# A change to a kernel

A Trainium2 kernel in raw Bass. Each change is traced through the code before it is run; then its result is given, and at the end why.

## The inputs

From the reference program:

~~~python
kernel_name = 'mk_gnn_resnorm_d4_gnn_r8_66ef4c'
~~~

The reference program's inputs, by name, type and shape:

~~~text
x: float32 [6250, 128]
src: int32 [100000]
dst: int32 [100000]
edge_type_32: int32 [100000]
edge_weight: float32 [100000]
L0_gnn_W_lin: float32 [128, 128]
L0_gnn_b_lin: float32 [128]
L0_gnn_W_att: float32 [256, 4]
L0_gnn_b_att: float32 [4]
L1_gnn_W1: float32 [128, 128]
L1_gnn_b1: float32 [128]
L1_gnn_W2: float32 [128, 128]
L1_gnn_b2: float32 [128]
L2_gnn_W_r: float32 [32, 128, 128]
L2_gnn_Wq_w: float32 [128, 128]
L2_gnn_Wq_b: float32 [128]
L2_gnn_Wk_w: float32 [384, 128]
L2_gnn_Wk_b: float32 [128]
L2_gnn_rule_emb: float32 [100, 128]
L2_gnn_bias: float32 [128]
L2_gnn_ln_gamma: float32 [128]
L2_gnn_ln_beta: float32 [128]
L2_gnn_rule_ids: int32 [4]
L3_gnn_W: float32 [128, 128]
L3_gnn_a_src: float32 [128]
L3_gnn_a_dst: float32 [128]
L3_gnn_bias: float32 [128]
~~~

## The kernel

This version passes the check below. Parts that the changes do not touch are left out, as marked.

~~~python
from contextlib import ExitStack
import concourse.bass as bass
from concourse import mybir
P = 128
D = 128
N_NODES = 6250
N_EDGES = 100000
HEADS = 4
TYPES = 32
RULES = 4
NB = 50
NP = P * NB
NREAL = N_NODES // NB
NC = 784
EP = P * NC
# ... lines 16 to 18 left out
KRING = 6
STEPS = NC // (2 * U)
PAD_NODE = NP - 1
WIDE = 1024
# ... lines 23 to 31 left out
ROW0 = D + 3 * HEADS
# ... lines 33 to 37 left out
I32 = mybir.dt.int32
AX = mybir.AxisListType.X
class Space:
    def __init__(self, nc, name):
        self.nc, self.name, self.ctx, self.sems = nc, name, ExitStack(), []
# ... lines 43 to 50 left out
    def sb(self, name, shape, dt=F32):
        return self.ctx.enter_context(self.nc.sbuf_tensor(f"{self.name}_{name}", shape, dt))
    def ps(self, name, shape, dt=F32):
        return self.ctx.enter_context(self.nc.psum_tensor(f"{self.name}_{name}", shape, dt))
    def sem(self, name):
        self.sems.append(self.nc.alloc_semaphore(f"{self.name}_{name}"))
        return self.sems[-1]
    def block(self):
        return self.nc.Block()
# ... lines 60 to 64 left out
    eng.nop(nofuse=True)
class Chain:
    def __init__(self, eng, sem):
        self.eng, self.sem, self.n, self.step, self.per, self.k = eng, sem, 0, None, 0, 0
# ... lines 69 to 74 left out
    def add(self, ins):
        ins.then_inc(self.sem, 1)
        if self.step is None:
            self.n += 1
        else:
            self.k += 1
    def value(self, back=0):
        return self.n - back if self.step is None else self.step * self.per + (self.n + self.k - back)
    def until(self, back=0, alone=False):
# ... lines 84 to 91 left out
def bc_last(ap, n):
    return ap.unsqueeze(2).to_broadcast([ap.shape[0], ap.shape[1], n])
# ... lines 94 to 103 left out
    half = block // 2
# ... lines 105 to 126 left out
    def __init__(self, nc, s, g, keys, pay=None):
        self.nc, self.g, self.keys, self.pay = nc, g, keys, pay
        self.turn = [s.ps(f"turn{q}", [P, 4, P]) for q in range(2)]
# ... lines 130 to 189 left out
        for at, (kind, _, _) in enumerate(self.steps):
# ... lines 191 to 216 left out
        half = WIDE // 2
        for at, (kind, _, _) in enumerate(self.steps):
# ... lines 219 to 238 left out
        self.nc, self.g, self.raw, self.turns = nc, g, raw, turns
        self.hi, self.lo = s.sb(name + "hib", [P, NC], BF16), s.sb(name + "lob", [P, NC], BF16)
# ... lines 241 to 279 left out
def sort_by_source(nc, g, a, wide, keys, rows, sjn, raw, count_src, count_dst, src_s, at_dst):
    W8 = D + 2 * HEADS
    groups = [list(range(b, min(b + 3, NB))) for b in range(0, NB, 3)]
    with Space(nc, "sa") as s:
# ... lines 284 to 286 left out
        tmp = s.sb("tmp", [P, WIDE], I32)
        bits = s.sb("bits", [P, 8], I32)
        back = s.sb("back", [P, NC], I32)
# ... lines 290 to 294 left out
        net = Network(nc, s, g, keys)
        cleared, zeroed, counted = s.sem("cleared"), s.sem("zeroed"), s.sem("counted")
        fkey = s.sb("fkey", [P, NC])
        hi, lo = s.sb("hi", [P, NC]), s.sb("lo", [P, NC])
        tallies = [Tally(nc, s, g, name, raw[:, k], net.turns) for k, name in enumerate(("s", "t"))]
        ready, io, vs, filled = s.sem("ready"), s.sem("io"), s.sem("vs"), s.sem("filled")
        edges, plain, nodes, weights, other, padded = (s.sem(n) for n in ("edges", "plain", "nodes", "weights", "other", "padded"))
        set_up, w_ready, b_ready, scored = s.sem("setup"), s.sem("wready"), s.sem("bready"), s.sem("scored")
        tpd, xt, pmd, taken, compact = (s.sem(n) for n in ("tpd", "xt", "pmd", "taken", "compact"))
# ... lines 304 to 306 left out
        with s.block() as block:
# ... lines 308 to 419 left out
            def _(sp):
# ... lines 421 to 452 left out
                sp.dma_start(by_nodes(g.scores0), sjn).then_inc(sjs, 16)
                sp.dma_start(by_nodes(g.scores_i), rows[:, :, D:D + HEADS]).then_inc(sis, 16)
                sp.wait_ge(net.ranked, net.per * net.stages - net.late)
                sp.dma_start(g.sorted_a.rearrange("(p j) -> p j", j=WIDE), keys[net.result][0:ROWS, :].bitcast(I32)).then_inc(kept, 16)
                sp.wait_ge(kept, 16)
                sp.dma_start(back[:], g.sorted_a.rearrange("(p j) -> p j", j=NC)).then_inc(fetched, 16)
# ... lines 459 to 462 left out
                sp.wait_ge(filled, 16 * sum(-(-NC * n // (U * QROW)) for _, n in zs))
def spread_terms(nc, table, order, rows, k, sent):
# ... lines 465 to 472 stand in the diff
        net = Network(nc, s, g, keys, pay)
        vs, ready, kept, fetched, filled = (s.sem(n) for n in ("vs", "ready", "kept", "fetched", "filled"))
        fkey = s.sb("fkey", [P, NC])
        hi, lo = s.sb("hi", [P, NC]), s.sb("lo", [P, NC])
        off = s.ps("off", [P, 2])
        pos = [Positions(nc, s, g, f"p{k}", counts[k], starts[k], off[:, k:k + 1]) for k in range(2)]
# ... lines 479 to 486 stand in the diff
                nc.gpsimd.iota(nid_i[:], pattern=[[1, NB]], base=EP, channel_multiplier=NB).then_inc(numbered, 1)
                run.first_term(pool)
                fetch_columns(nc, g, at_dst, sj, got, 0)
                pool.wait_ge(placed, 1)
                spread_terms(nc, g.spread_s, orders[0], rows, 0, sent[0])
# ... lines 492 to 497 stand in the diff
                chain = Chain(eng, vs)
# ... lines 499 to 502 left out
                v.memset(g.src[:, NC:], 0.0).then_inc(ready, 1)
# ... lines 504 to 517 left out
                net.on_vector(eng, place)
                eng.wait_ge(fetched, 16 * 2)
                chain(v.tensor_scalar(part, back, (1 << MID) - 1, None, ALU.bitwise_and))
                chain(v.tensor_copy(g.src[:, 0:NC], part))
                chain(v.tensor_scalar(part, back, MID, TYPES - 1, ALU.logical_shift_right, ALU.bitwise_and))
                chain(v.tensor_copy(g.type[:], part))
# ... lines 524 to 542 stand in the diff
                run.on_scalar(act, 0)
# ... lines 544 to 549 stand in the diff
                sp.dma_start(g.prefix[EP:EP + 1, :], g.zero[0:1, 0:D]).then_inc(rowed, 16)
                sp.dma_start(g.prefix[EP + 1:, :].rearrange("(p c) f -> p (c f)", c=STRANDS), g.zero[:, 0:STRANDS * D]).then_inc(rowed, 16)
                sp.dma_start(g.prefix3[EP:EP + 1, :], nothing[:]).then_inc(rowed, 16)
                sp.dma_start(g.prefix3[EP + 1:, :], g.zero[:, 0:W3]).then_inc(rowed, 16)
                sp.dma_start(g.stats[EP:EP + 1, :], g.zero[0:1, 0:8]).then_inc(rowed, 16)
                sp.dma_start(g.stats[EP + 1:, :], g.zero[:, 0:8]).then_inc(rowed, 16)
                flat = g.spread_q[0:EP, :].rearrange("(p j) w -> p (j w)", j=NC)
                for i in range(NC // U):
# ... lines 558 to 563 stand in the diff
                sp.dma_start(g.sorted_w.rearrange("(p j) -> p j", j=WIDE), pay[net.result][0:ROWS, :]).then_inc(kept, 16)
                sp.wait_ge(kept, 16 * 2)
                sp.dma_start(back, g.sorted_d.rearrange("(p j) -> p j", j=NC)).then_inc(fetched, 16)
# ... lines 567 to 569 left out
                sp.wait_ge(fetched, 16 * 2)
                stats = g.stats[0:EP].rearrange("(p j) w -> p j w", j=NC)
# ... lines 572 to 578 stand in the diff
        self.full = s.sb(name + "full", [P, P])
        self.some = s.sb(name + "some", [P, NB])
        self.lead_i = s.sb(name + "leadi", [P, 1], I32)
        if by_strand:
            self.strand_i = s.sb(name + "strandi", [P, STRANDS], I32)
            self.strand_full = s.sb(name + "strandfull", [P, STRANDS * P])
        self.end_i = s.sb(name + "endi", [P, NB], I32)
        self.start_i = s.sb(name + "starti", [P, NB], I32)
WIDTH, RING, ACCS = 16, 6, 2
BATCHES = [(lo, lo + WIDTH) for lo in range(0, NC - WIDTH, WIDTH)] + [(NC - WIDTH, NC - WIDTH // 2), (NC - WIDTH // 2, NC)]
class Aside:
# ... lines 590 to 593 left out
    def on_vector(self, eng, chain, k):
        pass
    def on_scalar(self, act, k):
        pass
    def on_pool(self, pool, k):
        pass
    def on_tensor(self, pe, k):
        pass
def halved(hot):
    return [hot[:, 0:NB // 2], hot[:, NB // 2:NB]]
class Picks:
    def __init__(self, nc, s, g, nodes, hot, columns):
        self.nc, self.g, self.nodes, self.hot, self.columns = nc, g, nodes, hot, columns
# ... lines 607 to 622 left out
        for i, (lo, hi) in enumerate(self.parts):
# ... lines 624 to 642 left out
        for i, (lo, hi) in enumerate(self.parts):
# ... lines 644 to 649 left out
    def on_scalar(self, act, k, slot, weighed):
# ... lines 651 to 653 left out
        if k >= RING:
            act.wait_ge(weighed, k - RING + 1)
        self.nc.scalar.copy(slot, self.found[:]).then_inc(self.placed, 1)
# ... lines 657 to 663 stand in the diff
        aside.psum(s)
        ys, us, es, weighed, summed = s.sem("ys"), s.sem("us"), s.sem("es"), s.sem("weighed"), s.sem("summed")
        indexed = s.sem("indexed")
        got = [s.sem(f"got{r}") for r in range(RING)]
        stored = [s.sem(f"sto{r}") for r in range(ACCS)]
# ... lines 669 to 676 left out
        with s.block() as block:
# ... lines 678 to 706 left out
            def _(pe):
                for k in range(len(BATCHES)):
                    picks.on_tensor(pe, k)
                    aside.on_tensor(pe, k)
# ... lines 711 to 728 left out
            def _(sp):
# ... lines 730 to 733 left out
                for r in range(ACCS):
                    sp.wait_ge(stored[r], 16 * len(range(r, len(BATCHES), ACCS)))
class Online3:
    wide = D + 2
    def __init__(self, sd, ends):
        self.sd, self.ends = sd, ends
    def end(self, last):
        self.v.tensor_copy(self.ends, last[:, D:D + 2])
    def __call__(self, nc, s, us, es, weighed, order, rows, msg, acc):
        self.nc, self.us, self.es, self.acc = nc, us, es, acc
        self.rows, self.msg, self.v, self.order, self.weighed = rows, msg, nc.vector, order, weighed
        self.gap = s.sb("gap", [P, NC])
# ... lines 746 to 762 stand in the diff
        chain(v.tensor_tensor_scan(most, gap, e, self.most[:, lo:lo + 1], ALU.add, ALU.max))
        chain.add(v.tensor_tensor(d[:, 1], e, most, ALU.subtract))
# ... lines 765 to 777 stand in the diff
TURNS = [(lo, lo + ABREAST) for lo in range(0, STRIDE - ABREAST, ABREAST)] + [(STRIDE - ABREAST, STRIDE - ABREAST // 2), (STRIDE - ABREAST // 2, STRIDE)]
def strands(ap, lo, hi):
# ... lines 780 to 784 left out
def sum_strands(nc, name, g, order, table, prefix, width, weigh, aside, spot=None):
    with Space(nc, name) as s:
        rows = s.sb("rows", [P, RING, WIDTH, width])
        msg = s.sb("msg", [P, WIDTH, D])
        acc = s.sb("acc", [P, ACCS, WIDTH, D])
        keep, kept = s.ps("keep", [P, STRIDE, STRANDS]), s.ps("kept", [P, STRANDS, D])
        idx = s.sb("idx", [P, NC], I32)
        aside.psum(s)
        ys, us, es, weighed, summed = s.sem("ys"), s.sem("us"), s.sem("es"), s.sem("weighed"), s.sem("summed")
        indexed = s.sem("indexed")
        got = [s.sem(f"got{r}") for r in range(RING)]
        stored = [s.sem(f"sto{r}") for r in range(ACCS)]
        w = weigh(nc, s, us, es, weighed, rows, msg)
        full = sum(hi - lo == ABREAST for lo, hi in TURNS)
# ... lines 799 to 840 left out
            def _(pe):
                for k in range(len(TURNS)):
                    if picks:
                        picks.on_tensor(pe, k)
                    aside.on_tensor(pe, k)
# ... lines 846 to 878 left out
    def on_scalar(self, act, k, n):
        pass
    def __init__(self, weight):
        self.weight = weight
    def __call__(self, nc, s, us, es, weighed, rows, msg):
        self.rows, self.msg, self.v, self.weighed = rows, msg, nc.vector, weighed
# ... lines 885 to 890 left out
        rows, msg = by_strand(self.rows[:, k % RING, 0:n, 0:D]), by_strand(self.msg[:, 0:n])
        factor, half = self.factors[:, lo:hi].rearrange("p j c -> p c j"), STRANDS // 2
# ... lines 893 to 896 left out
class Attended0(Weighed):
    def __init__(self, sj):
        self.sj = sj
    def __call__(self, nc, s, us, es, weighed, rows, msg):
        self.nc, self.us, self.es = nc, us, es
        self.a = s.sb("a", [P, 2, WIDTH, HEADS])
        self.b = s.sb("b", [P, 2, WIDTH, HEADS])
        self.share = s.ps("share", [P, 2, WIDTH, HEADS])
        self.rows, self.msg, self.v, self.weighed = rows, msg, nc.vector, weighed
        return self
    def weigh(self, eng, chain, k, lo, hi):
        n = STRANDS * (hi - lo)
        v, a, b, rows, half = self.v, self.a[:, k % 2, 0:n], self.b[:, k % 2, 0:n], self.rows[:, k % RING, 0:n], n // 2
        sj = self.sj.rearrange("p w (c j) -> p c j w", c=STRANDS)[:, :, lo:hi]
# ... lines 911 to 913 left out
        eng.wait_ge(self.es, k + 1)
        share = self.share[:, k % 2, 0:n]
# ... lines 916 to 919 left out
        chain.add(weigh(slice(0, half)))
        weigh(slice(half, n)).then_inc(self.weighed, 1)
        chain.until()
        eng.wait_ge(self.weighed, k + 1)
    def on_scalar(self, eng, k, n):
# ... lines 925 to 934 stand in the diff
        v.tensor_reduce(self.full[:], strands(keep, 0, STRIDE), AX, ALU.min).then_inc(self.gone, 1)
        for c in range(STRANDS):
            lo, hi = c * STRIDE, (c + 1) * STRIDE
            chain.add(v.memset(run[:, lo:lo + 1], float(lo)))
            chain.add(v.tensor_tensor_scan(run[:, lo + 1:hi], keep[:, lo + 1:hi], keep[:, lo + 1:hi], 1.0, ALU.mult, ALU.min))
# ... lines 940 to 949 left out
    def on_tensor(self, pe):
        pe.wait_ge(self.gone, 1)
        for c in range(STRANDS):
            mm = self.nc.tensor.matmul(self.ps[:, :, c], self.full[:, c:c + 1].to_broadcast([P, P]), self.g.ident[:], start=True, stop=True)
        mm.then_inc(self.spread, 1)
# ... lines 955 to 959 left out
            def _(sp):
                for dst, src in pairs:
                    sp.dma_start(dst, src).then_inc(ld, 16)
                sp.wait_ge(ld, 16 * len(pairs))
# ... lines 964 to 969 left out
def by_nodes(table):
    return table.rearrange("(p b) w -> p b w", b=NB)
GROUP = 4
GROUPS = [list(range(b, min(b + GROUP, NB))) for b in range(0, NB, GROUP)]
# ... lines 974 to 976 left out
def span(group):
    return slice(group[0], group[-1] + 1)
class Completion:
    def __init__(self, nc, s, g, order, prefix, width, ps):
        self.nc, self.g, self.order, self.prefix = nc, g, order, prefix
        self.ps, self.row, self.shifted = ps, s.sb("leadrow", [P, width]), s.sb("shifted", [P, P])
        self.turned, self.moved, self.back = s.sem("cturned"), s.sem("cmoved"), s.sem("cback")
        self.lead, self.fixed, self.sent, self.cleared = s.sem("clead"), s.sem("cfixed"), s.sem("csent"), s.sem("ccleared")
    def on_pool(self, pool):
        where = self.order.lead_i
        self.nc.gpsimd.indirect_dma_start(out=self.row[:], out_offset=None, in_=self.prefix,
                                          in_offset=bass.IndirectOffsetOnAxis(ap=where[:, 0:1], axis=0)).then_inc(self.lead, 16)
        pool.wait_ge(self.fixed, 1)
        self.nc.gpsimd.indirect_dma_start(out=self.prefix, out_offset=bass.IndirectOffsetOnAxis(ap=where[:, 0:1], axis=0),
                                          in_=self.row[:], in_offset=None).then_inc(self.sent, 16)
        pool.wait_ge(self.sent, 16)
    def on_tensor(self, pe):
        self.nc.tensor.transpose(self.ps[:, 0], self.g.tail[:, 0], self.g.ident[:]).then_inc(self.turned, 1)
        pe.wait_ge(self.moved, 1)
        self.nc.tensor.transpose(self.ps[:, 1], self.shifted[:], self.g.ident[:]).then_inc(self.back, 1)
# ... lines 997 to 1006 left out
    def __init__(self, nc, s, g, order, prefix, ps, back):
        self.nc, self.g, self.order, self.prefix = nc, g, order, prefix
        self.ps, self.back, self.row, self.shifted = ps, back, s.sb("leadrow", [P, STRANDS, D]), s.sb("shifted", [P, P, STRANDS])
        self.turned, self.moved, self.returned = s.sem("cturned"), s.sem("cmoved"), s.sem("cback")
        self.lead, self.fixed, self.sent, self.cleared = s.sem("clead"), s.sem("cfixed"), s.sem("csent"), s.sem("ccleared")
# ... lines 1012 to 1023 left out
        ps = self.ps.rearrange("p u q -> p (u q)").rearrange("p (q c) -> p q c", c=STRANDS)
# ... lines 1025 to 1033 left out
        shifted, ps = self.shifted[:].rearrange("p q c -> p (q c)"), self.ps.rearrange("p u q -> p (u q)")
# ... lines 1035 to 1044 left out
    def __init__(self, nc, s, g, name):
        self.nc, self.g = nc, g
        self.m, self.r = s.sb(name + "m", [P, NB]), s.sb(name + "r", [P, NB])
        self.sq = s.sb(name + "sq", [P, GROUP, D])
        self.asked, self.squared, self.rooted = s.sem(name + "asked"), s.sem(name + "squared"), s.sem(name + "rooted")
# ... lines 1050 to 1064 left out
    def on_scalar(self, act, k, y):
        self.square(act, k, y)
        self.root(act, k, k)
    def apply(self, eng, chain, k, out, y, done, root=None):
# ... lines 1069 to 1074 left out
    for k, group in enumerate(GROUPS):
# ... lines 1076 to 1079 left out
    def __init__(self, nc, s, g, rows, some):
        self.nc, self.g, self.xl, self.some = nc, g, rows[:, :, 0:D], some
        self.none, self.part = s.sb("none", [P, NB]), s.sb("xlpart", [P, GROUP, D])
# ... lines 1083 to 1096 left out
        vs, normed, stored = s.sem("vs"), s.sem("normed"), s.sem("stored")
        got = [s.sem(f"got{k}") for k in range(len(GROUPS))]
        with s.block() as block:
            @block.gpsimd
            def _(pool):
                done.on_pool(pool)
                fetch_groups(nc, g.prefix, O.dst, agg, got)
            @block.tensor
            def _(pe):
                done.on_tensor(pe)
# ... lines 1107 to 1121 left out
            def _(act):
                for k, group in enumerate(GROUPS):
                    norm.on_scalar(act, k, agg[:, span(group)])
            @block.sync
            def _(sp):
                for group in GROUPS:
                    sp.wait_ge(normed, group[-1] + 1)
                    sp.dma_start(by_nodes(g.table1)[:, span(group)], g.x[:, span(group)]).then_inc(stored, 16)
                sp.wait_ge(stored, 16 * len(GROUPS))
# ... lines 1131 to 1136 left out
        self.ids, self.rows = s.sb("ids", [RULES, 1], I32), s.sb("rows", [RULES, D])
# ... lines 1138 to 1140 left out
        self.ld, self.got, self.avg, self.m1, self.a1, self.m2, self.a2, self.m3 = (
            s.sem(n) for n in ("ld", "tgot", "avg", "m1", "a1", "m2", "a2", "m3"))
    def psum(self, s):
        bank, n = s.ps("p", [P, 2 * P + 3 * (TYPES + RULES)]), TYPES + RULES
# ... lines 1145 to 1157 left out
        for dst, src in loads:
            act.dma_start(dst, src).then_inc(self.ld, 16)
    def on_pool(self, pool, k):
        if k == 20:
            pool.wait_ge(self.ld, self.loads)
            self.nc.gpsimd.indirect_dma_start(out=self.rows[:], out_offset=None, in_=self.a["L2_gnn_rule_emb"],
                                              in_offset=bass.IndirectOffsetOnAxis(ap=self.ids[:, 0:1], axis=0)).then_inc(self.got, 16)
# ... lines 1165 to 1204 left out
        ph, py = s.ps("ph", [P, GROUP, P]), s.ps("py", [P, GROUP, P])
# ... lines 1206 to 1209 left out
        vs, added, turned, took, hidden, rectified = (s.sem(m) for m in ("vs", "added", "turned", "took", "hidden", "rectified"))
        out, read, normed, turned2, took2, scored = (s.sem(m) for m in ("out", "read", "normed", "turned2", "took2", "scored"))
        q_ready, k_ready, stored, sent = s.sem("qready"), s.sem("kready"), s.sem("stored"), s.sem("sent")
        got = [s.sem(f"got{k}") for k in range(n)]
# ... lines 1214 to 1274 left out
                def add(i):
                    b = span(GROUPS[i])
                    eng.wait_ge(got[i], 16 * len(GROUPS[i]))
                    v.tensor_tensor(agg[:, b], agg[:, b], g.x[:, b], ALU.add).then_inc(added, 1)
# ... lines 1279 to 1347 left out
    def __init__(self, nc, s, g, a):
        self.nc, self.g, self.a = nc, g, a
        self.w, self.wT, self.att = s.sb("w", [P, W3]), s.sb("wT", [P, D]), s.sb("att", [P, 2])
        self.bias2, self.gamma, self.beta, self.bias3 = (s.sb(n, [P, D]) for n in ("bias2", "gamma", "beta", "bias3"))
        self.ld, self.m1, self.a1, self.m2 = (s.sem(n) for n in ("ld", "m1", "a1", "m2"))
        self.loads = 16 * 7
# ... lines 1354 to 1362 left out
        for dst, src in loads:
# ... lines 1364 to 1385 left out
        wide, init, first = s.sb("wide", [P, NC, 2]), s.sb("init", [P, W3]), s.sb("first", [P, 1], I32)
# ... lines 1387 to 1390 left out
        vs, scaled, normed, turned, took, scored, ready = (s.sem(m) for m in ("vs", "scaled", "normed", "turned", "took", "scored", "ready"))
# ... lines 1392 to 1482 left out
    def __init__(self, nc, s, g, order, prefix, ends, ps, rows_ps):
        super().__init__(nc, s, g, order, prefix, W3, ps)
        self.ends, self.rows_ps = ends, rows_ps
        self.pre, self.carry = s.sb("pre", [P, 6, P]), s.sb("carry", [P, 4, P])
        self.top, self.f = s.sb("ctop", [P, 4]), s.sb("cf", [P, 4])
        self.asked, self.made, self.asked2, self.made2, self.vs = (s.sem(n) for n in ("casked", "cmade", "casked2", "cmade2", "cvs"))
# ... lines 1489 to 1497 left out
    def on_scalar(self, act):
        act.wait_ge(self.asked, 1)
        self.nc.scalar.activation(self.pre[:, 4:6], self.pre[:, 2:4], ACT.Exp).then_inc(self.made, 1)
        act.wait_ge(self.asked2, 1)
        self.nc.scalar.activation(self.f[:, 0:2], self.top[:, 2:4], ACT.Exp).then_inc(self.made2, 1)
# ... lines 1503 to 1539 left out
    def __init__(self, nc, s, hn):
        self.nc, self.hn, self.own = nc, hn, s.sb("own", [P, NB])
    def on_vector(self, eng, chain, k):
        if k == 20:
            v, own = self.nc.vector, self.own[:]
            chain(v.tensor_tensor(own, self.hn[:, :, D], self.hn[:, :, D + 1], ALU.add))
            chain(v.scalar_tensor_tensor(own, own, 0.2, own, ALU.mult, ALU.max))
# ... lines 1547 to 1557 left out
            def _(pool):
                done.on_pool(pool)
                fetch_groups(nc, g.prefix3, O.dst, agg, got)
            @block.tensor
            def _(pe):
                done.on_tensor(pe)
# ... lines 1564 to 1624 left out
class Positions:
    def __init__(self, nc, s, g, name, count, start, off):
        self.nc, self.g, self.count, self.start, self.off = nc, g, count, start, off
        self.upto = s.sb(name + "upto", [P, NB])
        self.tot, self.offd = s.sem(name + "tot"), s.sem(name + "offd")
    def on_vector(self, eng, chain):
# ... lines 1631 to 1635 left out
        chain(v.tensor_scalar(self.start, self.upto[:], self.off, None, ALU.add))
    def on_tensor(self, pe):
# ... lines 1638 to 1647 stand in the diff
        v.tensor_copy(self.edge[:, 0:1], key[:, NC - 1:NC]).then_inc(self.a1, 1)
        chain(v.memset(self.row[:], -1.0))
        chain.add(v.tensor_tensor(keep[:, 1:NC], key[:, 1:NC], key[:, 0:NC - 1], ALU.is_equal))
# ... lines 1651 to 1654 left out
        v.tensor_reduce(self.edge[:, 1:2], keep[:], AX, ALU.min).then_inc(self.a3, 1)
        eng.wait_ge(self.m3, 1)
        chain(v.tensor_copy(self.order.full[:], self.ps[:, 1]))
    def on_tensor(self, pe):
# ... lines 1659 to 1683 left out
def row_leads(nc, s, name, g, o, run):
    v = nc.vector
    lead = s.sb(name + "lead", [P, 2])
# ... lines 1687 to 1696 left out
FETCHED = [0, 264, 528, NC]
CHUNKS = list(zip(FETCHED, FETCHED[1:]))
LOOKED = NC - FETCHED[2]
QUAD, PAIR, MASKS = 4, 2, 8
def fetch_columns(nc, g, at_dst, sj, got, c):
    for j in range(FETCHED[c], FETCHED[c + 1]):
# ... lines 1703 to 1715 stand in the diff
        v.tensor_copy(self.first[:], self.src_s[:, 0:1]).then_inc(self.named, 1)
    def first_term(self, pool):
        pool.wait_ge(self.named, 1)
        self.nc.gpsimd.indirect_dma_start(out=self.init[:], out_offset=None, in_=self.g.scores_i,
                                          in_offset=bass.IndirectOffsetOnAxis(ap=self.first[:, 0:1], axis=0)).then_inc(self.started, 16)
    def prepare(self, chain):
        v, both = self.nc.vector, self.both
# ... lines 1723 to 1725 left out
    def terms(self, eng, chain):
        eng.wait_ge(self.loaded, 16)
# ... lines 1728 to 1750 left out
    def on_scalar(self, act, c):
        lo, hi = CHUNKS[c]
        act.wait_ge(self.asked, c + 1)
        x = self.x[:, :, 0:hi - lo].rearrange("p t j w -> p t (j w)")
        self.nc.scalar.activation(x, x, ACT.Exp).then_inc(self.made, 1)
class LookUp:
# ... lines 1757 to 1809 left out
    def on_vector(self, eng):
        v = self.nc.vector
        eng.wait_ge(self.dug, 2)
        for m in range(self.pairs + 1):
            r, at = m * PAIR // MASKS, m * PAIR % MASKS
            if m < self.pairs:
                if at == 0:
                    if r >= 2:
                        eng.wait_ge(self.picked, (r - 1) * MASKS // PAIR)
                    v.tensor_tensor(self.mask[:, r % 2], bc_mid(self.g.iota[:, 0:NB], MASKS),
                                    bc_last(self.lo[:, r * MASKS:(r + 1) * MASKS], NB), ALU.is_equal).then_inc(self.masked, 1)
# ... lines 1821 to 1827 left out
            if m:
                eng.wait_ge(self.picked, m)
                j = FETCHED[2] + PAIR * (m - 1)
# ... lines 1831 to 1842 stand in the diff
    def on_pool(self, pool):
        where = self.order.lead_i
        self.nc.gpsimd.indirect_dma_start(out=self.row[:], out_offset=None, in_=self.g.stats,
                                          in_offset=bass.IndirectOffsetOnAxis(ap=where[:, 0:1], axis=0)).then_inc(self.lead, 16)
        pool.wait_ge(self.fixed, 1)
        self.nc.gpsimd.indirect_dma_start(out=self.g.stats, out_offset=bass.IndirectOffsetOnAxis(ap=where[:, 0:1], axis=0),
                                          in_=self.row[:], in_offset=None).then_inc(self.sent, 16)
        pool.wait_ge(self.sent, 16)
    def on_tensor(self, pe):
# ... lines 1852 to 1859 left out
    def on_scalar(self, act):
        act.wait_ge(self.asked, 1)
        self.nc.scalar.activation(self.pre[:, 4:6], self.pre[:, 2:4], ACT.Exp).then_inc(self.made, 1)
        act.wait_ge(self.asked2, 1)
        self.nc.scalar.activation(self.f[:], self.f[:], ACT.Exp).then_inc(self.made2, 1)
    def before(self, chain):
        v, pre, carry = self.nc.vector, self.pre, self.carry
        v.memset(carry[:, 0], 0.0)
        v.memset(carry[:, 1], -BIG)
        v.tensor_scalar(self.b4[:], self.order.keep[:, 0:1].to_broadcast([P, HEADS]), BIG, -BIG, ALU.mult, ALU.add)
        chain(v.tensor_scalar(pre[:, 0], self.order.full[0:HEADS, :], BIG, -BIG, ALU.mult, ALU.add))
    def on_vector(self, eng, chain):
# ... lines 1872 to 1882 left out
        v.tensor_tensor_scan(carry[:, 0, 1:P], pre[:, 5, 0:P - 1], run[:, 0:P - 1], 0.0, ALU.mult, ALU.add).then_inc(self.moved, 1)
        eng.wait_ge(self.returned, 1)
        eng.wait_ge(self.lead, 16)
# ... lines 1886 to 1889 left out
        eng.wait_ge(self.made2, 1)
        chain(v.tensor_tensor(top[:, 0], self.back[:, 0], f[:, HEADS:8], ALU.mult))
# ... lines 1892 to 1959 stand in the diff
def layer0(nc, g, O, rows, sj_d, spare):
# ... lines 1961 to 1967 stand in the diff
        self.one, self.two = one, two
    def psum(self, s):
# ... lines 1970 to 1973 left out
    def on_vector(self, eng, chain, k):
        self.one.on_vector(eng, chain, k)
        self.two.on_vector(eng, chain, k)
    def on_scalar(self, act, k):
        self.one.on_scalar(act, k)
        self.two.on_scalar(act, k)
    def on_pool(self, pool, k):
        self.one.on_pool(pool, k)
        self.two.on_pool(pool, k)
    def on_tensor(self, pe, k):
        self.one.on_tensor(pe, k)
        self.two.on_tensor(pe, k)
# ... lines 1986 to 2076 left out
    def on_scalar(self, act, k):
        if k:
            return
        for r in range(RULES):
            act.wait_ge(self.asked, r + 1)
            self.nc.scalar.activation(self.ex[:, r], self.ex[:, r], ACT.Exp).then_inc(self.made, 1)
# ... lines 2083 to 2243 left out
def kernel_body(nc, a, out, layers=4):
    with Space(nc, "g") as s:
# ... lines 2246 to 2260 left out
        g.src, g.dst = s.sb("src", [P, NC + 16]), s.sb("dst", [P, NC + 16])
        g.type, g.weight = s.sb("type", [P, NC]), s.sb("weight", [P, NC])
        O.dst = Order(s, "do", True)
        with Space(nc, "first") as f:
            rows, sjn, sj = f.sb("rows", [P, NB, ROW0]), f.sb("sjn", [P, NB, HEADS]), f.sb("sj", [P, NC, HEADS])
# ... lines 2266 to 2272 stand in the diff
                g.zero, g.steps = q.sb("zero", [P, U * QROW]), q.sb("steps", [P, P, TALLY], BF16)
                wide = q.sb("wide", [P, 4, WIDE], I32)
                keys = [q.sb(f"key{h}", [P, WIDE]) for h in range(2)]
                pay = [wide[:, 3, :].bitcast(F32), q.sb("pay1", [P, WIDE])]
# ... lines 2277 to 2287 stand in the diff
        'L2_gnn_Wk_b', 'L2_gnn_rule_emb', 'L2_gnn_bias', 'L2_gnn_ln_gamma', 'L2_gnn_ln_beta', 'L2_gnn_rule_ids',
        'L3_gnn_W', 'L3_gnn_a_src', 'L3_gnn_a_dst', 'L3_gnn_bias']
# ... lines 2290 to 2305 left out
~~~

## The check

Each version is built for the chip and then run in the instruction-level simulator with its race detector on. The run must end, and the outputs must be finite and agree with the reference within bounds. A version can fail by a data race, a semaphore race, a deadlock, NaN or inf, wrong values, a read of memory that it has not written, or a refusal by the build. The simulator fills memory that was never written with NaN and refuses most reads of bytes that still belong to an earlier tile.

## Change 1, to the kernel above

~~~diff
--- before.py
+++ after.py
@@ -465,8 +465,10 @@
     for b in range(NB):
         nc.gpsimd.indirect_dma_start(out=table, out_offset=bass.IndirectOffsetOnAxis(ap=order.start_i[:, b:b + 1], axis=0),
                                      in_=rows[:, b, D + k * HEADS:D + (k + 1) * HEADS], in_offset=None).then_inc(sent, 16)
-def sort_by_target(nc, g, a, wide, keys, pay, counts, starts, at_dst, sjn, sj, got, rows, orders, sent, raw, src_s, ends):
+def sort_by_target(nc, g, a, wide, keys, pay, counts, starts, at_dst, sjn, sj, got, rows, orders, sent, raw, src_s, sj_d):
+    n = len(GROUPS)
     with Space(nc, "sd") as s:
+        ends = s.sb("ends", [P, 8])
         tmp = s.sb("tmp", [P, WIDE], I32)
         back, part = raw[:, 0], raw[:, 1]
         nothing, rowed = s.sb("nothing", [1, W3]), s.sem("rowed")
@@ -479,8 +481,16 @@
         nid_i, nid = s.sb("nidi", [P, NB], I32), s.sb("nid", [P, NB])
         look = LookUp(nc, s, g, net, at_dst, sjn, sj, fkey[:], hi[:], lo[:], tmp[:].bitcast(F32))
         numbered, placed = s.sem("numbered"), s.sem("placed")
-        run = Running(nc, s, g, orders[0], sj, got, src_s, ends, wide[:, 0:3].rearrange("p k j -> p (k j)").bitcast(F32), keys[0][:, 0:NC])
-        leads = row_leads(nc, s, "e0", g, orders[0], keys[1][:, 0:NC - 1])
+        run = Running(nc, s, g, orders[0], sj, got, src_s, wide[:, 0:3].rearrange("p k j -> p (k j)").bitcast(F32), keys[0][:, 0:NC])
+        leads = [row_leads(nc, s, f"e{k}", g, orders[k], keys[1][:, 0:NC - 1]) for k in range(2)]
+        bank = [net.turn[h][:].rearrange("p u q -> p (u q)") for h in range(2)]
+        carry = CarryStats(nc, s, g, orders[0], ends, bank[0], pay[1][:])
+        marks = Marks(nc, s, g, "md", g.dst, orders[1], run.marks.ps, run.marks.nbr)
+        strand_ends = StrandEnds(nc, s, g, orders[1], keys[0][:, 0:NC], bank[1])
+        nodes = tmp[:, 0:NB * 8].bitcast(F32).rearrange("p (b w) -> p b w", w=8)
+        first, init = s.sb("firstd", [P, 1], I32), s.sb("initd", [P, HEADS])
+        named, started, loaded, ready, tabled, half = (s.sem("n" + m) for m in ("named", "started", "loaded", "ready", "tabled", "half"))
+        taken = [s.sem(f"taken{k}") for k in range(n)]
         with s.block() as block:
             @block.gpsimd
             def _(pool):
@@ -492,6 +502,15 @@
                 fetch_columns(nc, g, at_dst, sj, got, 1)
                 pool.wait_ge(placed, 2)
                 spread_terms(nc, g.spread_0, orders[1], rows, 1, sent[1])
+                pool.wait_ge(run.stored, 16 * len(CHUNKS))
+                carry.on_pool(pool)
+                for k, group in enumerate(GROUPS):
+                    for b in group:
+                        nc.gpsimd.indirect_dma_start(out=nodes[:, b, :], out_offset=None, in_=g.stats,
+                                                     in_offset=bass.IndirectOffsetOnAxis(ap=orders[0].end_i[:, b:b + 1], axis=0)).then_inc(taken[k], 16)
+                pool.wait_ge(named, 1)
+                nc.gpsimd.indirect_dma_start(out=init[:], out_offset=None, in_=g.scores0,
+                                             in_offset=bass.IndirectOffsetOnAxis(ap=first[:, 0:1], axis=0)).then_inc(started, 16)
             @block.vector
             def _(eng):
                 v = nc.vector
@@ -524,19 +543,39 @@
                 chain(v.tensor_scalar(part, back, HIGH, None, ALU.logical_shift_right))
                 v.tensor_scalar(g.dst[:, 0:NC], part, -float(KEY0), None, ALU.add)
                 run.marks.on_vector(eng, chain)
-                leads(chain)
+                leads[0](chain)
                 run.prepare(chain)
+                carry.before(chain)
                 run.terms(eng, chain)
                 run.chunk(eng, chain, 0)
                 look.on_vector(eng)
                 run.chunk(eng, chain, 1)
                 run.chunk(eng, chain, 2)
-                v.tensor_copy(ends, run.both[:, NC]).then_inc(run.ended, 1)
+                v.tensor_copy(ends[:], run.both[:, NC]).then_inc(run.ended, 1)
+                v.tensor_copy(first[:], g.dst[:, 0:1]).then_inc(named, 1)
+                carry.on_vector(eng, chain)
+                marks.on_vector(eng, chain)
+                leads[1](chain)
+                strand_ends.on_vector(eng, chain)
+                for k, group in enumerate(GROUPS):
+                    b = span(group)
+                    eng.wait_ge(taken[k], 16 * len(group))
+                    chain.add(v.tensor_copy(rows[:, b, D + HEADS:D + 2 * HEADS], nodes[:, b, HEADS:8]))
+                    chain(v.tensor_scalar(nodes[:, b, 0:HEADS], nodes[:, b, 0:HEADS], 1e-16, None, ALU.add))
+                    v.reciprocal(rows[:, b, D + 2 * HEADS:ROW0], nodes[:, b, 0:HEADS]).then_inc(ready, 1)
+                eng.wait_ge(loaded, 16)
+                eng.wait_ge(started, 16)
+                for w in range(HEADS):
+                    chain.add(v.tensor_tensor_scan(sj_d[:, w, :], orders[1].keep[:], run.si[:, :, w], init[:, w:w + 1], ALU.mult, ALU.add))
             @block.tensor
             def _(pe):
                 net.on_tensor(pe, lambda t: pos[t].on_tensor(pe) if t < 2 else None)
                 run.marks.on_tensor(pe)
                 look.on_tensor(pe)
+                pe.wait_ge(run.ended, 1)
+                carry.on_tensor(pe)
+                marks.on_tensor(pe)
+                strand_ends.on_tensor(pe)
             @block.scalar
             def _(act):
                 net.on_scalar(act)
@@ -544,6 +583,7 @@
                 look.on_scalar(act)
                 run.on_scalar(act, 1)
                 run.on_scalar(act, 2)
+                carry.on_scalar(act)
             @block.sync
             def _(sp):
                 sp.wait_ge(ready, 1)
@@ -558,6 +598,7 @@
                     sp.dma_start(flat[:, i * U * QROW:(i + 1) * U * QROW], g.zero[:]).then_inc(filled, 16)
                 sp.wait_ge(sent[0], 16 * NB)
                 sp.dma_start(run.si[:], g.spread_s[0:EP, :].rearrange("(p j) w -> p j w", j=NC)).then_inc(run.loaded, 16)
+                sp.dma_start(by_nodes(g.table0)[:, :, 0:D + HEADS], rows[:, :, 0:D + HEADS]).then_inc(half, 16)
                 sp.wait_ge(net.ranked, net.per * net.stages - net.late)
                 sp.dma_start(g.sorted_d.rearrange("(p j) -> p j", j=WIDE), keys[net.result][0:ROWS, :].bitcast(I32)).then_inc(kept, 16)
                 sp.wait_ge(net.ranked, net.per * net.stages)
@@ -572,7 +613,14 @@
                 for c, (lo, hi) in enumerate(CHUNKS):
                     sp.wait_ge(run.scanned, HEADS * (c + 1))
                     sp.dma_start(stats[:, lo:hi], run.both[:, 1 + lo:1 + hi]).then_inc(run.stored, 16)
-                sp.wait_ge(run.stored, 16 * len(CHUNKS))
+                sp.wait_ge(sent[1], 16 * NB)
+                sp.dma_start(run.si[:], g.spread_0[0:EP, :].rearrange("(p j) w -> p j w", j=NC)).then_inc(loaded, 16)
+                for k, group in enumerate(GROUPS):
+                    b = span(group)
+                    sp.wait_ge(ready, k + 1)
+                    sp.dma_start(by_nodes(g.table0)[:, b, D + HEADS:ROW0], rows[:, b, D + HEADS:ROW0]).then_inc(tabled, 16)
+                sp.wait_ge(half, 16)
+                sp.wait_ge(tabled, 16 * n)
 class Order:
     def __init__(self, s, name, by_strand=False):
         self.keep = s.sb(name + "keep", [P, NC])
@@ -657,7 +705,7 @@
 def sum_messages(nc, name, g, order, table, prefix, width, weigh, aside, spot):
     with Space(nc, name) as s:
         rows = s.sb("rows", [P, RING, WIDTH, width])
-        msg = s.sb("msg", [P, WIDTH, D])
+        msg = s.ps("msg", [P, WIDTH, D])
         wide = weigh.wide
         acc = s.sb("acc", [P, ACCS, WIDTH, wide])
         idx = s.sb("idx", [P, NC], I32)
@@ -746,17 +794,17 @@
         self.most = s.sb("most", [P, NC + 1])
         self.e, self.old = s.sb("e", [P, WIDTH]), s.sb("old", [P, WIDTH])
         self.d = s.sb("d", [P, 2, 2, WIDTH])
-        self.x = s.sb("xx", [P, 2, 2, WIDTH])
+        self.x, self.share = s.sb("xx", [P, 2, WIDTH]), s.ps("share", [P, 2, WIDTH])
         return self
     def start(self, chain):
         v = self.v
         chain.add(v.memset(self.most[:, 0:1], -BIG))
         chain(v.tensor_scalar(self.gap[:], self.order.keep[:], BIG, -BIG, ALU.mult, ALU.add))
     def factor(self, k, lo, u):
-        return self.x[:, k % 2, 0, u:u + 1]
+        return self.x[:, k % 2, u:u + 1]
     def weigh(self, eng, chain, k, lo, hi, before):
         n, h = hi - lo, k % 2
-        v, e, old, d, x = self.v, self.e[:, 0:n], self.old[:, 0:n], self.d[:, h, :, 0:n], self.x[:, h, :, 0:n]
+        v, e, old, d, x, share = self.v, self.e[:, 0:n], self.old[:, 0:n], self.d[:, h, :, 0:n], self.x[:, h, 0:n], self.share[:, h, 0:n]
         rows, out, gap, most = self.rows[:, k % RING, 0:n], self.acc[:, k % ACCS, 0:n], self.gap[:, lo:hi], self.most[:, 1 + lo:1 + hi]
         chain(v.tensor_tensor(e, rows[:, :, D], self.sd[:, lo:hi], ALU.add))
         chain(v.scalar_tensor_tensor(e, e, 0.2, e, ALU.mult, ALU.max))
@@ -765,13 +813,14 @@
         chain(v.tensor_tensor(old, gap, self.most[:, lo:hi], ALU.add))
         v.tensor_tensor(d[:, 0], old, most, ALU.subtract).then_inc(self.us, 1)
         chain.add(v.tensor_copy(out[:, :, D], most))
-        eng.wait_ge(self.es, k + 1)
-        v.tensor_tensor(self.msg[:, 0:n], rows[:, :, 0:D], bc_last(x[:, 1], D), ALU.mult).then_inc(self.weighed, 1)
-        chain.add(v.tensor_tensor_scan(out[:, :, D + 1], x[:, 0], x[:, 1], before[:, D + 1:D + 2], ALU.mult, ALU.add))
+        eng.wait_ge(self.es, 2 * (k + 1))
+        v.tensor_tensor(self.msg[:, 0:n], rows[:, :, 0:D], bc_last(share, D), ALU.mult).then_inc(self.weighed, 1)
+        chain.add(v.tensor_tensor_scan(out[:, :, D + 1], x, share, before[:, D + 1:D + 2], ALU.mult, ALU.add))
         eng.wait_ge(self.weighed, k + 1)
     def on_scalar(self, eng, k, n):
         eng.wait_ge(self.us, k + 1)
-        self.nc.scalar.activation(self.x[:, k % 2, :, 0:n], self.d[:, k % 2, :, 0:n], ACT.Exp).then_inc(self.es, 1)
+        self.nc.scalar.activation(self.share[:, k % 2, 0:n], self.d[:, k % 2, 1, 0:n], ACT.Exp).then_inc(self.es, 1)
+        self.nc.scalar.activation(self.x[:, k % 2, 0:n], self.d[:, k % 2, 0, 0:n], ACT.Exp).then_inc(self.es, 1)
 STRANDS = 4
 STRIDE = NC // STRANDS
 ABREAST = WIDTH // STRANDS
@@ -925,10 +974,10 @@
         eng.wait_ge(self.us, k + 1)
         self.nc.scalar.activation(self.b[:, k % 2, 0:n], self.a[:, k % 2, 0:n], ACT.Exp).then_inc(self.es, 1)
 class StrandEnds:
-    def __init__(self, nc, s, g, order):
+    def __init__(self, nc, s, g, order, run, bank):
         self.nc, self.g, self.order = nc, g, order
-        self.run, self.lead, self.own = s.sb("srun", [P, NC]), s.sb("slead", [P, STRANDS]), s.sb("sown", [P, STRANDS])
-        self.full, self.ps = s.sb("sfull", [P, STRANDS]), s.ps("sps", [P, P, STRANDS])
+        self.run, self.lead, self.own = run, s.sb("slead", [P, STRANDS]), s.sb("sown", [P, STRANDS])
+        self.full, self.ps = s.sb("sfull", [P, STRANDS]), bank.rearrange("p (q c) -> p q c", c=STRANDS)
         self.gone, self.spread = s.sem("sgone"), s.sem("sspread")
     def on_vector(self, eng, chain):
         v, g, keep, run, lead, own = self.nc.vector, self.g, self.order.keep[:], self.run, self.lead, self.own
@@ -1638,10 +1687,10 @@
         pe.wait_ge(self.tot, 1)
         self.nc.tensor.matmul(self.off, self.g.after[:], self.upto[:, NB - 1:NB], start=True, stop=True).then_inc(self.offd, 1)
 class Marks:
-    def __init__(self, nc, s, g, name, key, order):
+    def __init__(self, nc, s, g, name, key, order, ps, nbr):
         self.nc, self.g, self.key, self.order = nc, g, key, order
         self.edge, self.row = s.sb(name + "edge", [P, 2]), s.sb(name + "row", [1, P])
-        self.ps, self.nbr = s.ps(name + "ps", [P, 2, P]), s.ps(name + "nbr", [P, 1])
+        self.ps, self.nbr = ps, nbr
         self.a1, self.a2, self.a3, self.m1, self.m2, self.m3 = (s.sem(name + n) for n in ("a1", "a2", "a3", "m1", "m2", "m3"))
     def on_vector(self, eng, chain):
         v, key, keep = self.nc.vector, self.key, self.order.keep
@@ -1703,13 +1752,13 @@
         nc.gpsimd.indirect_dma_start(out=sj[:, j, :], out_offset=None, in_=g.scores0,
                                      in_offset=bass.IndirectOffsetOnAxis(ap=at_dst[:, j:j + 1], axis=0)).then_inc(got[c], 16)
 class Running:
-    def __init__(self, nc, s, g, so, sj, got, src_s, ends, spare, gap):
-        self.nc, self.g, self.so, self.sj, self.got, self.src_s, self.ends = nc, g, so, sj, got, src_s, ends
+    def __init__(self, nc, s, g, so, sj, got, src_s, spare, gap):
+        self.nc, self.g, self.so, self.sj, self.got, self.src_s = nc, g, so, sj, got, src_s
         self.si, self.both, self.gap = s.sb("si", [P, NC, HEADS]), s.sb("both", [P, NC + 1, 8]), gap
         most = max(hi - lo for lo, hi in CHUNKS)
         self.x = spare[:, 0:2 * most * HEADS].rearrange("p (t j w) -> p t j w", t=2, w=HEADS)
         self.first, self.init = s.sb("first", [P, 1], I32), s.sb("init", [P, HEADS])
-        self.marks = Marks(nc, s, g, "ms", src_s, so)
+        self.marks = Marks(nc, s, g, "ms", src_s, so, s.ps("msps", [P, 2, P]), s.ps("msnbr", [P, 1]))
         self.named, self.started, self.loaded, self.asked, self.made, self.scanned, self.stored, self.ended = (
             s.sem("r" + n) for n in ("named", "started", "loaded", "asked", "made", "scanned", "stored", "ended"))
     def name(self, v):
@@ -1831,12 +1880,11 @@
                 v.tensor_reduce(self.sj[:, j:j + PAIR, :], self.prod[:, (m - 1) % 2].rearrange("p c l h -> p c h l"), AX, ALU.add).then_inc(self.kept, 1)
         eng.wait_ge(self.kept, self.pairs)
 class CarryStats:
-    def __init__(self, nc, s, g, order, ends):
+    def __init__(self, nc, s, g, order, ends, bank, spare):
         self.nc, self.g, self.order, self.ends = nc, g, order, ends
-        bank = s.ps("cbank", [P, 2 * (P + HEADS)])
         self.ps = bank[0:HEADS, 0:2 * P].rearrange("p (t q) -> p t q", t=2)
-        self.back = bank[:, 2 * P:].rearrange("p (t w) -> p t w", t=2)
-        self.pre, self.carry = s.sb("cpre", [HEADS, 6, P]), s.sb("ccarry", [HEADS, 2, P])
+        self.back = bank[:, 2 * P:2 * (P + HEADS)].rearrange("p (t w) -> p t w", t=2)
+        self.pre, self.carry = (spare[0:HEADS, lo * P:hi * P].rearrange("p (k q) -> p k q", q=P) for lo, hi in ((0, 6), (6, 8)))
         self.row, self.b4, self.top, self.f = s.sb("crow", [P, 8]), s.sb("cb4", [P, HEADS]), s.sb("ctop", [P, 2, HEADS]), s.sb("cf", [P, 8])
         self.turned, self.asked, self.made, self.moved, self.returned = (s.sem("c" + n) for n in ("turned", "asked", "made", "moved", "returned"))
         self.asked2, self.made2, self.lead, self.fixed, self.sent = (s.sem("c" + n) for n in ("asked2", "made2", "lead", "fixed", "sent"))
@@ -1892,68 +1940,6 @@
         chain(v.tensor_tensor(row[:, 0:HEADS], row[:, 0:HEADS], f[:, 0:HEADS], ALU.mult))
         chain(v.tensor_tensor(row[:, 0:HEADS], row[:, 0:HEADS], top[:, 0], ALU.add))
         v.tensor_copy(row[:, HEADS:8], top[:, 1]).then_inc(self.fixed, 1)
-def source_softmax(nc, g, O, rows, so, sent, sj_d, ends):
-    n = len(GROUPS)
-    with Space(nc, "st") as s:
-        wide0, run = s.sb("wide0", [P, NC, HEADS]), s.sb("run", [P, NC - 1])
-        first, init = s.sb("first", [P, 1], I32), s.sb("init", [P, HEADS])
-        nodes = s.sb("nodes", [P, NB, 8])
-        marks = Marks(nc, s, g, "md", g.dst, O.dst)
-        carry = CarryStats(nc, s, g, so, ends)
-        strand_ends = StrandEnds(nc, s, g, O.dst)
-        leads = row_leads(nc, s, "e1", g, O.dst, run[:])
-        vs, named, loaded, started, ready, tabled, half = (s.sem(m) for m in ("vs", "named", "loaded", "started", "ready", "tabled", "half"))
-        taken = [s.sem(f"taken{k}") for k in range(n)]
-        with s.block() as block:
-            @block.gpsimd
-            def _(pool):
-                carry.on_pool(pool)
-                for k, group in enumerate(GROUPS):
-                    for b in group:
-                        nc.gpsimd.indirect_dma_start(out=nodes[:, b, :], out_offset=None, in_=g.stats,
-                                                     in_offset=bass.IndirectOffsetOnAxis(ap=so.end_i[:, b:b + 1], axis=0)).then_inc(taken[k], 16)
-                pool.wait_ge(named, 1)
-                nc.gpsimd.indirect_dma_start(out=init[:], out_offset=None, in_=g.scores0,
-                                             in_offset=bass.IndirectOffsetOnAxis(ap=first[:, 0:1], axis=0)).then_inc(started, 16)
-            @block.tensor
-            def _(pe):
-                carry.on_tensor(pe)
-                marks.on_tensor(pe)
-                strand_ends.on_tensor(pe)
-            @block.vector
-            def _(eng):
-                v = nc.vector
-                chain = Chain(eng, vs)
-                v.tensor_copy(first[:], g.dst[:, 0:1]).then_inc(named, 1)
-                carry.before(chain)
-                carry.on_vector(eng, chain)
-                marks.on_vector(eng, chain)
-                leads(chain)
-                strand_ends.on_vector(eng, chain)
-                for k, group in enumerate(GROUPS):
-                    b = span(group)
-                    eng.wait_ge(taken[k], 16 * len(group))
-                    chain.add(v.tensor_copy(rows[:, b, D + HEADS:D + 2 * HEADS], nodes[:, b, HEADS:8]))
-                    chain(v.tensor_scalar(nodes[:, b, 0:HEADS], nodes[:, b, 0:HEADS], 1e-16, None, ALU.add))
-                    v.reciprocal(rows[:, b, D + 2 * HEADS:ROW0], nodes[:, b, 0:HEADS]).then_inc(ready, 1)
-                eng.wait_ge(loaded, 16)
-                eng.wait_ge(started, 16)
-                for w in range(HEADS):
-                    chain.add(v.tensor_tensor_scan(sj_d[:, w, :], O.dst.keep[:], wide0[:, :, w], init[:, w:w + 1], ALU.mult, ALU.add))
-            @block.scalar
-            def _(act):
-                carry.on_scalar(act)
-            @block.sync
-            def _(sp):
-                sp.dma_start(by_nodes(g.table0)[:, :, 0:D + HEADS], rows[:, :, 0:D + HEADS]).then_inc(half, 16)
-                sp.wait_ge(sent[1], 16 * NB)
-                sp.dma_start(wide0[:], g.spread_0[0:EP, :].rearrange("(p j) w -> p j w", j=NC)).then_inc(loaded, 16)
-                for k, group in enumerate(GROUPS):
-                    b = span(group)
-                    sp.wait_ge(ready, k + 1)
-                    sp.dma_start(by_nodes(g.table0)[:, b, D + HEADS:ROW0], rows[:, b, D + HEADS:ROW0]).then_inc(tabled, 16)
-                sp.wait_ge(half, 16)
-                sp.wait_ge(tabled, 16 * n)
 def blocks(ap):
     n = ap.shape[1] // P
     return ap[:, 0:n * P].rearrange("p (b q) -> p b q", q=P)
@@ -1961,7 +1947,7 @@
     with Space(nc, "l0r") as q:
         hot = [blocks(ap) for ap in spare]
         hot.append(q.sb("hot", [P, NB - sum(h.shape[1] for h in hot), P])[:])
-        sum_strands(nc, "l0z", g, O.dst, g.table0, g.prefix, ROW0, Attended0(sj_d[:]), Residual0(nc, q, g, rows, O.dst.some[:]), (rows, hot))
+        sum_strands(nc, "l0z", g, O.dst, g.table0, g.prefix, ROW0, Attended0(sj_d), Residual0(nc, q, g, rows, O.dst.some[:]), (rows, hot))
     tail0(nc, g, O)
 class Beside(Aside):
     def __init__(self, one, two):
@@ -2266,7 +2252,8 @@
             src_s, count_src, start_src = f.sb("srcs", [P, NC]), f.sb("csrc", [P, NB]), f.sb("ssrc", [P, NB])
             at_dst = f.sb("atdst", [P, NC], I32)
             count_dst, start_dst = f.sb("cdst", [P, NB]), f.sb("sdst", [P, NB])
-            got, ends = [f.sem(f"got{c}") for c in range(2)], f.sb("ends", [P, 8])
+            got = [f.sem(f"got{c}") for c in range(2)]
+            sj_d = sj[:].rearrange("p j w -> p (j w)").rearrange("p (w j) -> p w j", w=HEADS)
             sent = [f.sem(f"sent{k}") for k in range(2)]
             orders = (Order(f, "so"), O.dst)
             with Space(nc, "prep") as q:
@@ -2277,11 +2264,8 @@
                 raw = q.sb("raw", [P, 2, NC], I32)
                 sort_by_source(nc, g, a, wide, keys, rows, sjn[:], raw, count_src[:], count_dst[:], src_s[:], at_dst[:])
                 sort_by_target(nc, g, a, wide, keys, pay, (count_src[:], count_dst[:]), (start_src[:], start_dst[:]),
-                               at_dst, sjn[:], sj, got, rows, orders, sent, raw, src_s, ends[:])
-            with Space(nc, "mid") as q:
-                sj_d = q.sb("sjd", [P, HEADS, NC])
-                source_softmax(nc, g, O, rows, orders[0], sent, sj_d, ends[:])
-                layer0(nc, g, O, rows, sj_d, (sj[:].rearrange("p j w -> p (j w)"), src_s[:]))
+                               at_dst, sjn[:], sj, got, rows, orders, sent, raw, src_s, sj_d)
+            layer0(nc, g, O, rows, sj_d, (src_s[:], at_dst[:].bitcast(F32)))
         layers1_to_3(nc, g, O, a, out)
 _INS = ['x', 'src', 'dst', 'edge_type_32', 'edge_weight', 'L0_gnn_W_lin', 'L0_gnn_b_lin', 'L0_gnn_W_att', 'L0_gnn_b_att',
         'L1_gnn_W1', 'L1_gnn_b1', 'L1_gnn_W2', 'L1_gnn_b2', 'L2_gnn_W_r', 'L2_gnn_Wq_w', 'L2_gnn_Wq_b', 'L2_gnn_Wk_w',
~~~

### Trace

1. The hunks, in order.
 - `sort_by_target` takes `sj_d` instead of `ends`, sets `n = len(GROUPS)`, and allocates `ends` [P,8].
 - The setup adds a second lead set, `bank[0..1]` over `net.turn`, `CarryStats` on `bank[0]` and `pay[1]`, and `Marks` "md" on the PSUM of `run.marks`. It also adds `StrandEnds` on `keys[0]` and `bank[1]`, `nodes` over `tmp`, `firstd`, `initd`, and six semaphores bound to `named, started, loaded, ready, tabled, half`.
 - The Pool, Vector, Tensor, Scalar and Sync streams take over the work of `source_softmax`. That function and its Space go.
 - `sum_messages`: `msg` moves to PSUM. `Online3`: `x` is halved, `share` goes to PSUM, and there are two `es` increments per batch.
 - `StrandEnds`, `Marks` and `CarryStats` take buffers from outside, and `Running` drops `ends`.
 - `layer0` and `kernel_body`: `sj_d` is a view of `sj`, and the spare blocks are `src_s` and `at_dst`.

2. PSUM banks. `bank[0]` is 4·128 = 512 fp32. Carry uses columns 0..255 and 256..263, which fit. `StrandEnds` uses P·STRANDS = 512 columns of `bank[1]`, which fits. Does Tensor overwrite a bank that `look` still uses? It waits `pe.wait_ge(run.ended, 1)`, and `run.ended` is incremented after `look.on_vector(eng)` and chunk 2. Vector's use is over by then.

3. `Marks` "md" on shared `ps`/`nbr`. Vector's `run.marks.on_vector` ends with a chained read of `self.ps[:, 1]` long before `marks.on_vector`. The semaphores carry their own prefix, "md". Tensor runs carry, marks, strands, and Vector runs carry, marks, leads, strands, so the order agrees.

4. `pay[1]` holds `pre` (columns 0..767) and `carry` (768..1023), which is exactly WIDE = 1024. `carry.before` follows `eng.wait_ge(fetched, 16 * 2)`. The second fetch is issued after `sp.wait_ge(kept, 16 * 2)`, so the payload store has landed. `keys[0]` and `keys[1]` are covered by the same chain.

5. `nodes` takes 50·8 = 400 words of `tmp`, which has 1024. Pool writes them after `run.stored` reaches 48. That needs `run.scanned` of chunk 2, which Vector issues after `look.on_vector`. The inner readers of `tmp` in `LookUp` are partly left out, but the printed `eng.wait_ge(self.kept, self.pairs)` ends it.

6. The second load into `run.si` is issued after SP's waits on `run.scanned` up to HEADS·3 = 12 and on `sent[1]`. Vector reads it after `loaded` reaches 16. The destination `sj_d` overlays `sj`; its writer and the printed reader (the chunks) are both on Vector, with several waits between them.

7. Now the semaphores by name. The function already has `vs, ready, kept, fetched, filled = (s.sem(n) for n in (...))`. The changed code then executes `named, started, loaded, ready, tabled, half = (s.sem("n" + m) ...)`. This rebinds the Python name `ready` before `with s.block() as block`. Do the old uses still mean the old semaphore? The engine functions are defined after the rebinding and look up `ready` in the enclosing scope, so every use inside them means `nready`.

8. The increments on `nready`, in Vector's order: `v.memset(g.src[:, NC:], 0.0).then_inc(ready, 1)` makes it at least 1 at the start. Then the reciprocal of each group adds one. With n = 13 groups (12 of four, one of two), the value is at least 2 after group 0, 8 after group 6 and 14 after group 12. Left-out Vector lines could only add more increments; no printed line clears it.

9. The waits, on SP. The opening `sp.wait_ge(ready, 1)` is met by the memset as intended. Later, group k waits `sp.wait_ge(ready, k + 1)`.
 - k = 0: needs 1, true since the opening memset.
 - k = 6: needs 7, which is met by memset plus groups 0..5, so before group 6.
 - k = 12: needs 13, met after group 11.
 Each store can therefore go one group too early.

10. Does another wait close group 0? Before it SP has `sp.wait_ge(run.scanned, ...)` and `sp.wait_ge(sent[1], 16 * NB)`, neither of which comes after Vector's group 0. The load of `run.si` is only issued, and SP does not wait on `loaded`. The DMA reads `rows[:, b, D + HEADS:ROW0]`, columns 132..139. Vector writes 132..135 by `tensor_copy` and 136..139 by `v.reciprocal`, only after `taken[0]` reaches 64. That in turn needs `run.stored`, the carry gather, carry's `fixed`, its scatter and four gathers. Nothing orders the DMA read against these writes. In practice SP reads first.

11. In the removed code `ready` belonged to its own Space "st" and started at 0, so wait k+1 meant group k was complete. The merge loses exactly that.

12. What the early read sees: columns 132..135 hold the old score term. Columns 136..139 may never have been written, since `W8 = D + 2 * HEADS` in the earlier sort suggests only 136 columns; the writing lines are left out. Stale values or NaN in `table0` would be a consequence of the same unordered pair.

13. A neighbouring question is the `spread_terms` DMAs with k = 1, which read `rows` columns 132..135. Vector rewrites these after `taken[k]` without waiting for `sent[1]`. The Trainium skill's DMA page says a later descriptor's completion on one queue of one engine guarantees that the earlier one has finished reading. Whether the spread and gather descriptors meet on each engine's queue cannot be settled from the printed lines, so this remains a secondary doubt.

14. `Online3`. ACT adds 2 to `es` per batch and Vector waits `2 * (k + 1)`, so both results are done. `share` for k+1 shares a bank with k. ACT waits `us` k+2, and Vector reaches that increment after chained waits covering the scan of batch k, so the bank is not touched by both. The multiply has `rows` in SBUF and `share` in PSUM, and the scan has `x` in SBUF and `share` in PSUM: one PSUM tensor input each. `msg` is 16·128·4 = 8 KiB, four banks, and `share` takes one; the full PSUM total includes left-out tiles.

15. `layer0`: the spare tiles give 6 + 6 blocks of 128, leaving 38 blocks (19,456 bytes) for `hot`. `sj_d` stays live and is no longer in the spare list, so the view is not overwritten.

16. Weighing. The certain fault is the reused name `ready`: the group 0 store of `table0` passes on the memset's increment and is unordered with Vector's writes of the same `rows` bytes. The race detector should report this pair. NaN from unwritten reciprocal columns is the next candidate, through the same hole. The forecast is a data race.

Verdict before the run: it fails with a data race (chance of passing: 4 in 100).

### Result

The version read memory that it had not written, or went out of bounds.

~~~text
RuntimeError: Attempt to read data for sbuf tensor first_rows (id: 28) accessed memory that's partially uninitialized
~~~

## Trying a fix

Steps 7 to 12 found this fault. `first_rows` is `rows` of Space "first"; the partially uninitialized bytes are likely columns 136..139, read by group 0's `table0` store on the memset's increment. The per-group count needs its own name and semaphore, leaving `ready` to the memset.

~~~diff
--- before.py
+++ after.py
@@ -490,5 +490,5 @@
         nodes = tmp[:, 0:NB * 8].bitcast(F32).rearrange("p (b w) -> p b w", w=8)
         first, init = s.sb("firstd", [P, 1], I32), s.sb("initd", [P, HEADS])
-        named, started, loaded, ready, tabled, half = (s.sem("n" + m) for m in ("named", "started", "loaded", "ready", "tabled", "half"))
+        named, started, loaded, inverted, tabled, half = (s.sem("n" + m) for m in ("named", "started", "loaded", "inverted", "tabled", "half"))
         taken = [s.sem(f"taken{k}") for k in range(n)]
         with s.block() as block:
@@ -563,5 +563,5 @@
                     chain.add(v.tensor_copy(rows[:, b, D + HEADS:D + 2 * HEADS], nodes[:, b, HEADS:8]))
                     chain(v.tensor_scalar(nodes[:, b, 0:HEADS], nodes[:, b, 0:HEADS], 1e-16, None, ALU.add))
-                    v.reciprocal(rows[:, b, D + 2 * HEADS:ROW0], nodes[:, b, 0:HEADS]).then_inc(ready, 1)
+                    v.reciprocal(rows[:, b, D + 2 * HEADS:ROW0], nodes[:, b, 0:HEADS]).then_inc(inverted, 1)
                 eng.wait_ge(loaded, 16)
                 eng.wait_ge(started, 16)
@@ -618,5 +618,5 @@
                 for k, group in enumerate(GROUPS):
                     b = span(group)
-                    sp.wait_ge(ready, k + 1)
+                    sp.wait_ge(inverted, k + 1)
                     sp.dma_start(by_nodes(g.table0)[:, b, D + HEADS:ROW0], rows[:, b, D + HEADS:ROW0]).then_inc(tabled, 16)
                 sp.wait_ge(half, 16)
~~~

`inverted` starts at 0 and only the reciprocals raise it, so store k follows group k's writes, and 13 groups meet the last wait. The opening wait stays with the memset. The semaphore count is unchanged. The remaining risk is a second fault behind this one: left-out users of `tmp`, `pay[1]` or the `net.turn` banks, the `spread_terms` reads of step 13, or the new `Online3` buffers. A pass is likely. Chance of passing: 80 in 100.

The patched version passed the check.

The pass confirms that the shared count was the fault, and that a separate `inverted` cures it with no wait added and no part of the change given up; the patched version was not run on a chip. That the unwritten bytes were columns 136..139 remains a guess at left-out lines. The risks named for `tmp`, `pay[1]`, `net.turn` and `Online3` raised no report, but no run tested those hunks alone.

## Why change 1 failed

The deciding rule is in the code: a wait counts every increment on its semaphore, whichever instruction made it. Before the change the store loop and the memset had separate semaphores in separate Spaces, so `k + 1` counted reciprocals alone.

A chip could be harmed. Nothing orders the store of group k behind that group's `tensor_copy` and reciprocal, so `table0` can receive stale columns (not run).

The trace in hindsight. Steps 7 to 11 found the true cause, with correct counts. The error is in step 16, in the ranking and the forecast. Step 12 is true but stops short of the refusal: it called NaN or stale data a consequence of the unordered pair, and step 16 then ranked the race first.

A report of a race between the store and the reciprocal needs both accesses, and the reciprocal comes later. Step 10 had itself concluded that "SP reads first". The printed `v.reciprocal(rows[:, b, D + 2 * HEADS:ROW0], ...)` beside `W8 = D + 2 * HEADS` suggested that the last four columns had no earlier writer. The check refuses this store's read of unwritten memory when the read happens, so the uninitialized read is met first.

Step 13's second doubt, `spread_terms` with k = 1 against Vector's rewrite of 132..135, stands in the same lines in the patched version. The check accepted them there. Within one ring a later packet's write comes after an earlier packet's read. The Trainium skill's DMA page says that one SWDGE queue is allocated and that all 16 engines post a SWDGE DMA's increments, so a gather's full count comes after the reads of the spreads issued before it.

To carry over. When one function's body is merged into another, compare the Python names of the two semaphore sets, since a rebound name adds foreign increments to a counted wait. If the wait then passes before the bytes' first writer has run, the fault met first can be the uninitialized read, ahead of the race.
